# A change to a kernel

A Trainium2 kernel in Tile. Each change is traced through the code before it is run; then its result is given, and at the end why.

## The inputs

From the reference program:

~~~python
kernel_name = 'mk_perceiver_d4_seqx_r4_16a352'
~~~

The reference program's inputs, by name, type and shape:

~~~text
x: float32 [2, 64, 256]
ctx_768: float32 [2, 1024, 192]
mask_BxS2_bk0: bool [2, 1024]
L0_xattn_ln_x_g: float32 [192]
L0_xattn_ln_x_b: float32 [192]
L0_xattn_ln_l_g: float32 [256]
L0_xattn_ln_l_b: float32 [256]
L0_xattn_qn_g: float32 [64]
L0_xattn_kn_g: float32 [64]
L0_xattn_Wq: float32 [256, 256]
L0_xattn_Wkv: float32 [512, 192]
L0_xattn_Wlkv: float32 [512, 256]
L0_xattn_Wo: float32 [256, 256]
L0_xattn_bo: float32 [256]
L0_attn_Wq: float32 [256, 512]
L0_attn_Wkv: float32 [256, 128]
L0_attn_Wo: float32 [512, 256]
L0_attn_norm_w: float32 [256]
L0_attn_norm_b: float32 [256]
L0_attn_out_norm_w: float32 [256]
L0_attn_out_norm_b: float32 [256]
L0_ffn_router_w: float32 [8, 256]
L0_ffn_w1: float32 [8, 256, 512]
L0_ffn_w2: float32 [8, 512, 256]
L1_xattn_Wq: float32 [256, 256]
L1_xattn_bq: float32 [256]
L1_xattn_Wk: float32 [192, 256]
L1_xattn_bk: float32 [256]
L1_xattn_Wv: float32 [192, 256]
L1_xattn_bv: float32 [256]
L1_xattn_Wo: float32 [256, 256]
L1_xattn_bo: float32 [256]
L1_attn_W: float32 [32, 256]
L1_attn_b: float32 [32]
L1_ffn_gate_w: float32 [256, 8]
L1_ffn_w1: float32 [8, 256, 1024]
L1_ffn_b1: float32 [8, 1024]
L1_ffn_w2: float32 [8, 1024, 256]
L1_ffn_b2: float32 [8, 256]
L2_xattn_w_q: float32 [256, 1024]
L2_xattn_w_k: float32 [192, 1024]
L2_xattn_w_v: float32 [192, 1024]
L2_xattn_w_o: float32 [1024, 256]
L2_xattn_b_o: float32 [256]
L2_attn_qkv_w: float32 [256, 768]
L2_attn_qkv_b: float32 [768]
L2_attn_qn_scale: float32 [16]
L2_attn_qn_bias: float32 [16]
L2_attn_kn_scale: float32 [16]
L2_attn_kn_bias: float32 [16]
L2_attn_ttt_gate: float32 [256, 1024]
L2_attn_ttt_val: float32 [256, 1024]
L2_attn_ttt_proj: float32 [1024, 256]
L2_attn_proj_w: float32 [256, 256]
L2_attn_proj_b: float32 [256]
L2_ffn_router_w: float32 [8, 256]
L2_ffn_w_gate: float32 [8, 512, 256]
L2_ffn_w_up: float32 [8, 512, 256]
L2_ffn_w_down: float32 [8, 256, 512]
L3_xattn_Wq: float32 [256, 256]
L3_xattn_bq: float32 [256]
L3_xattn_Wk: float32 [192, 256]
L3_xattn_bk: float32 [256]
L3_xattn_Wv: float32 [192, 256]
L3_xattn_bv: float32 [256]
L3_xattn_W1: float32 [256, 512]
L3_xattn_b1: float32 [512]
L3_xattn_W2: float32 [512, 256]
L3_xattn_b2: float32 [256]
L3_attn_Wz: float32 [256, 256]
L3_attn_bz: float32 [256]
L3_attn_Wh: float32 [256, 256]
L3_attn_bh: float32 [256]
L3_ffn_Wg: float32 [256, 8]
L3_ffn_bg: float32 [8]
L3_ffn_W0: float32 [8, 256, 1024]
L3_ffn_b0: float32 [8, 1024]
L3_ffn_W1: float32 [8, 256, 1024]
L3_ffn_b1: float32 [8, 1024]
L3_ffn_W2: float32 [8, 1024, 256]
L3_ffn_b2: float32 [8, 256]
~~~

## The kernel

This version passes the check below. Parts that the changes do not touch are left out, as marked.

~~~python
from contextlib import ExitStack, contextmanager
import concourse.bass as bass
import concourse.tile as tile
from concourse import mybir
from concourse.masks import make_identity
from concourse._compat import with_exitstack
F32 = mybir.dt.float32
U8 = mybir.dt.uint8
BF16 = mybir.dt.bfloat16
U32 = mybir.dt.uint32
AF = mybir.ActivationFunctionType
ALU = mybir.AluOpType
# ... lines 13 to 35 left out
_SMALL = [("l0f", 8), ("l1f", 8), ("l2f", 8), ("l3f", 8), ("l1a", 32)]
def _places(columns):
    at, places = 0, {}
# ... lines 39 to 43 left out
COL, N_COL = _places(_COL)
SMALL, N_SMALL = _places(_SMALL)
@with_exitstack
def tile_perceiver(ctx: ExitStack, tc: tile.TileContext, i: dict, out: bass.AP):
    nc = tc.nc
    const = ctx.enter_context(tc.tile_pool(name="const", bufs=1))
    xpool = ctx.enter_context(tc.tile_pool(name="x", bufs=2))
    tok = ctx.enter_context(tc.tile_pool(name="tok", bufs=2))
    small = ctx.enter_context(tc.tile_pool(name="small", bufs=4))
    wpool = ctx.enter_context(tc.tile_pool(name="w", bufs=1))
    def stage_pool(**given):
        return tc.tile_pool(reuse_waits="tile", **given)
    psum_now = {"split": None, "scope": ctx.enter_context(ExitStack())}
    @contextmanager
    def psum(pairs, singles):
        if psum_now["split"] != (pairs, singles):
            scope = psum_now["scope"]
            scope.close()
            psum_now.update(
                split=(pairs, singles),
                a=scope.enter_context(stage_pool(name="ps_a", bufs=pairs, space=PSUM)),
                b=scope.enter_context(stage_pool(name="ps_b", bufs=singles, space=PSUM)),
            )
        yield
    def bank():
        return psum_now["b"].tile([P, 512], F32, tag="b", name="bank")
# ... lines 70 to 80 left out
    def evacuate_affine(dst, src, scale, bias):
        turn[0] ^= 1
        if turn[0]:
            nc.vector.tensor_scalar(dst, src, scale, bias, ALU.mult, ALU.add)
        else:
            nc.scalar.activation(dst, src, AF.Identity, bias=bias, scale=scale)
    def evacuate_bias(dst, src, bias):
# ... lines 88 to 90 left out
        else:
            nc.scalar.activation(dst, src, AF.Identity, bias=bias, scale=1.0)
    W_BUFS = {"w8": 6, "w4": 4, "w2": 6}
    def weight(name, index=None):
        src = i[name] if index is None else i[name][index]
# ... lines 96 to 98 left out
        tag = "w2" if size <= 2048 else "w4" if size <= 4096 else "w8"
# ... lines 100 to 115 left out
        at, n = ROW[name]
        return rows[:, at : at + n]
    def col(name, k=0):
        at, _ = COL[name]
        return cols[:, at + k : at + k + 1]
    def router(name, c):
        at, n = SMALL[name]
# ... lines 123 to 133 left out
    nc.gpsimd.affine_select(
        out=heads, in_=heads, pattern=[[-16, 8]], compare_op=ALU.is_ge, fill=0.0, base=0,
        channel_multiplier=1,
    )
    nc.gpsimd.affine_select(
        out=heads, in_=heads, pattern=[[16, 8]], compare_op=ALU.is_ge, fill=0.0, base=15,
# ... lines 140 to 149 left out
    place = const.tile([P, 1], F32, name="place")
    nc.gpsimd.iota(
        place, pattern=[[0, 1]], base=0, channel_multiplier=1,
# ... lines 153 to 156 left out
    for k in range(6, -1, -1):
        bit = bits[:, k : k + 1]
        nc.vector.tensor_scalar(bit, place, float(1 << k), None, ALU.is_ge)
        nc.vector.scalar_tensor_tensor(place, bit, -float(1 << k), place, ALU.mult, ALU.add)
# ... lines 161 to 174 left out
    def table_for(func, behind):
        nc.scalar.activation(junk, behind, func, scale=0.0)
    def rstd_of(var, n=1, then=None, bias=eps, scale=1.0):
        root, r = stat(n, "root"), stat(n, "rstd")
        nc.scalar.activation(root, var, AF.Sqrt, bias=bias, scale=scale)
# ... lines 180 to 199 left out
        for at in range(0, n, 4):
# ... lines 201 to 213 left out
    def residual(x, ps, bias=None):
# ... lines 215 to 222 left out
    def in_written_order(behind=None):
        traced = nc.cur_bb.bb.instructions
        first = len(traced)
        last = {}
        for ins in reversed(traced):
            if ins.engine == ET.PE:
                last[ET.PE] = ins
                break
        yield last
        def put_behind(ins, other):
            tc.add_manual_dep(
                ins, other.name,
                mybir.DependencyInfo(
                    mybir.DependencyClass.NoSync, mybir.DependencyReason.DATA
                ),
                reason="in_written_order",
            )
        for ins in nc.cur_bb.bb.instructions[first:]:
            if ins.engine in (ET.PE, ET.DVE, ET.Activation, ET.Pool):
                if ins.engine in last:
                    put_behind(ins, last[ins.engine])
                elif behind and ins.engine == ET.PE:
                    for other in behind.values():
                        if other.engine != ET.Pool:
                            put_behind(ins, other)
                last[ins.engine] = ins
    def keep_busy(n, ps=None):
        if ps is None:
            ps = bank()
        for _ in range(n):
            nc.tensor.matmul(ps[:, :D], ones, ctxA[:, 0, 0, :D], start=True, stop=True)
    waiting = []
# ... lines 255 to 259 left out
    def gate(xT, name, bias=None):
        ps = bank()
# ... lines 262 to 271 left out
        nc.scalar.activation(th, diff, AF.Tanh, scale=0.5)
        at = small.tile([P, 8], U32, tag="at", name="at")
# ... lines 274 to 284 left out
        ps = bank()
# ... lines 286 to 288 left out
        ps = bank()
        nc.tensor.matmul(ps[:, :D], cT, b2, start=True, stop=True)
        return residual(x, ps[:, :D])
    class Mix:
        def __init__(self, x, comb):
            self.x, self.comb = x, comb
# ... lines 295 to 303 left out
        ps = bank()
# ... lines 305 to 311 left out
    def context_values(ps, w, b, t, us=(0, 1)):
# ... lines 313 to 321 left out
    class NarrowKeys:
        def __init__(self, v_pool, bk):
            self.kT = {}
            self.v = v_pool.tile([P, NB, 2, 4, D], F32, name="n_v")
            self.bk = bk
        def room(self, pool, pieces):
            for c, b in pieces:
                self.kT[c, b] = pool.tile([P, 2, 512], F32, name=f"n_kT{c}{b}")
# ... lines 330 to 399 left out
    class NarrowKeysAhead(NarrowKeys):
        def evict_keys(self, dst, src, bias):
            nc.scalar.activation(dst, src, AF.Identity, bias=bias, scale=1.0)
        def evict_values(self, dst, src):
            nc.scalar.copy(dst, src)
    def steps(work, n=9):
        for _, _ in zip(range(n), work):
            pass
    PAIRS, OVER = 4, 4
    class Counting:
        def __init__(self, pool):
            def made(n, name):
                return pool.tile([P, n], F32, name=name)
            self.count = made(P, "count1")
            nc.gpsimd.iota(
                self.count, pattern=[[1, P]], base=1, channel_multiplier=0,
                allow_small_or_imprecise_dtypes=True,
            )
            self.upto = made(P, "upto")
            nc.gpsimd.affine_select(
                out=self.upto, in_=ones, pattern=[[1, P]], compare_op=ALU.is_ge, fill=0.0,
                base=0, channel_multiplier=-1,
            )
            p = made(1, "pcol")
            nc.gpsimd.iota(
                p, pattern=[[0, 1]], base=0, channel_multiplier=1,
                allow_small_or_imprecise_dtypes=True,
            )
            p32 = made(1, "pmod")
            for k, src in ((5, p), (6, p32)):
                nc.vector.scalar_tensor_tensor(
                    p32, bits[:, k : k + 1], -float(1 << k), src, ALU.mult, ALU.add
                )
            is_of = made(8, "is_of")
            nc.vector.tensor_scalar(is_of, iota8, p32, None, ALU.is_equal)
            self.first_of = is_of[:, :PAIRS]
            self.change = made(PAIRS, "change")
            nc.vector.tensor_tensor(
                self.change, is_of[:, PAIRS:], is_of[:, :PAIRS], ALU.subtract
            )
            self.p, self.p32 = p, p32
            self.less_sums = made(24, "less_sums")
        def router_sums(self):
# ... lines 443 to 455 stand in the diff
                return self.more.tile([P, n], F32, name="more_w")
            return wpool.tile([P, n], F32, tag=tag, bufs=W_BUFS[tag], name=f"{self.name}_w_sb")
        def keep(self, key, t, wide):
            self.at[key] = lambda c, f: t[:, c * wide + f.start : c * wide + f.stop]
        def load(self, r):
            for n in self.order:
                src = i[f"{self.name}_w{n}"]
                _, _, chunks, wide = src.shape
                for j in range(2):
                    t = self.room(self.place(r, n), chunks * wide)
                    nc.sync.dma_start(t, src[r + PAIRS * j].rearrange("p c f -> p (c f)"))
                    self.keep((r, j, n), t, wide)
        def fetch(self, j, n, index, pool):
# ... lines 469 to 475 stand in the diff
                t, None, src.rearrange("e p c f -> (e p) (c f)"),
                bass.IndirectOffsetOnAxis(ap=index[:, j : j + 1], axis=0),
                bounds_check=8 * P - 1, oob_is_err=False,
            )
            self.keep((OVER, j, n), t, wide)
    def quarter_tile(j):
        return slice(j * 32, j * 32 + 32), j
    class Level:
        def __init__(self, name, act, width, gated, least, biases=None, b2=None, bias=None):
            self.name, self.act, self.width, self.gated = name, act, width, gated
            self.least, self.step = least, 64 - least
            self.biases, self.b2, self.bias = biases, b2, bias
        def room_for_sums(self):
            low, high = slice(0, 512), slice(512, 1024)
            ps = two_banks()
            if self.width == 512:
                return [[(ps[:, low], 1, low, 0), (ps[:, high], 1, high, 1)]]
            if not self.gated:
                return [[(ps[:, low], 1, low, 0), (ps[:, high], 1, high, 1)]]
            other = two_banks()
# ... lines 496 to 505 left out
    def experts(level, x, shelf, pool, over_pool, fill):
        count, width, name = consts.count, level.width, level.name
# ... lines 508 to 516 left out
        def hidden(r, half, tiles):
            for part, n, f, _ in half:
                for c in range(2):
                    for s, j in tiles:
                        nc.tensor.matmul(
                            part[s], xg[r][:, c, s], shelf.at[r, j, n](c, f),
# ... lines 523 to 525 left out
        def add_biases(r, halves):
            for half in halves:
                for part, _, _, k in half:
# ... lines 529 to 533 left out
        def gates(r, half, h):
            if r not in prods:
                prods[r] = pool.tile([P, width], F32, name="m_prod", bufs=2)
            if not level.gated:
                for k, (part, _, _, _) in enumerate(half):
# ... lines 539 to 568 left out
        def out_of(r, ps, tiles):
            last = width // P - 1
            for f in range(last + 1):
                for s, j in tiles:
                    nc.tensor.matmul(
                        ps[s, :D], hT[r][:, f, s], shelf.at[r, j, 2](f, slice(0, D)),
                        start=(f == 0), stop=(f == last),
# ... lines 576 to 580 left out
            if level.b2 is not None:
                nc.tensor.matmul(acc, cT, level.b2, start=True, stop=False, skip_group_check=True)
        def scatter(r):
            nc.tensor.matmul(
                acc, from_slot[:, r], y[r], start=(r == 0 and level.b2 is None),
                stop=(r >= PAIRS - 1), skip_group_check=True,
            )
        def read_split(r):
            split[r] = nc.values_load(
                split_at[0:1, r : r + 1], engines=[ET.PE], min_val=0, max_val=1,
                skip_runtime_bounds_check_because="a comparison wrote it",
            )
        def by_tiles(r, behind, work):
            with tc.If(split[r] == 1) as shared:
                with in_written_order(behind):
                    work(level.tiles_of(True))
            with shared.Else():
                with in_written_order(behind):
                    work(level.tiles_of(False))
        with in_written_order() as done:
# ... lines 601 to 613 stand in the diff
            accumulate(ps[:, :8], [(xT[:, c, :], router(name, c)) for c in range(2)])
            lg, best = stat(8, "logits"), stat(8, "best")
            nc.vector.scalar_tensor_tensor(
                lg, consts.less_sums_of(name), mv[:, 0:1], ps[:, :8], ALU.mult, ALU.add
            )
            if level.bias is None:
                nc.vector.tensor_scalar(lg, lg, r_, None, ALU.mult)
            else:
                nc.vector.scalar_tensor_tensor(lg, lg, r_, level.bias, ALU.mult, ALU.add)
            nc.vector.max(best, lg)
            at = small.tile([P, 8], U32, tag="at", name="at")
            nc.vector.max_index(at, best, lg)
            atf = stat(8, "atf")
            nc.vector.tensor_copy(atf, at)
            first, second, mask = (pool.tile([P, 8], F32, name=f"m_m{k}") for k in range(3))
            nc.vector.tensor_scalar(first, iota8, atf[:, 0:1], None, ALU.is_equal)
            nc.vector.scalar_tensor_tensor(
                mask, iota8, atf[:, 1:2], first, ALU.is_equal, ALU.add
            )
            away = pool.tile([P, 8], F32, name="m_away")
# ... lines 634 to 636 left out
            nc.scalar.activation(th, diff, AF.Tanh, scale=0.5)
            fill(1)
            ps = bank()
            nc.tensor.matmul(ps[:, 8:16], ones, mask, start=True, stop=True)
            nc.tensor.matmul(ps[:, :8], consts.upto, mask, start=True, stop=False)
            nc.tensor.matmul(ps[:, :8], ident, away, start=False, stop=True)
            fill(2)
# ... lines 644 to 676 left out
            def owned(r):
# ... lines 678 to 680 left out
                nc.vector.tensor_scalar(
                    own[r], count, limit[:, r : r + 1], consts.change[:, r : r + 1],
                    ALU.is_gt, ALU.mult,
                )
                nc.vector.tensor_scalar(
                    own[r], own[r], consts.first_of[:, r : r + 1], None, ALU.add
# ... lines 687 to 707 left out
            more = pool.tile([P, 8], F32, name="m_more")
            any_over = small.tile([P, 1], U32, tag="any", name="any_over")
            most = stat(name="g_most")
            nc.vector.tensor_tensor(more, number, limit, ALU.subtract)
            nc.vector.tensor_reduce(most, more, AX.X, ALU.max)
# ... lines 713 to 729 left out
        def over_features():
            mine, upto_e, off = (pool.tile([P, 8], F32, name=f"m_n{k}") for k in range(3))
            nc.vector.tensor_scalar(mine, more, 32.0, None, ALU.is_gt)
            nc.vector.scalar_tensor_tensor(mine, more, 0.0, mine, ALU.is_gt, ALU.add)
# ... lines 734 to 742 left out
            index = small.tile([P, 4], U32, tag="index", name="index")
            nc.vector.tensor_scalar(index, expert, float(P), consts.p, ALU.mult, ALU.add)
# ... lines 745 to 751 left out
            place = stat(2, "place_over")
            for k, m in enumerate((first, second)):
                nc.vector.scalar_tensor_tensor(
                    mine, m, 1.0, off, ALU.mult, ALU.mult, accum_out=place[:, k : k + 1]
                )
            over, over_w, one_w = (
                pool.tile([P, P], F32, name=n) for n in ("over", "over_w", "one_w")
            )
            nc.vector.tensor_scalar(over, count, place[:, 0:1], None, ALU.is_equal)
            nc.vector.tensor_scalar(over_w, over, w[:, 0:1], None, ALU.mult)
            nc.vector.tensor_scalar(
                one_w, count, place[:, 1:2], w[:, 1:2], ALU.is_equal, ALU.mult
            )
            nc.vector.scalar_tensor_tensor(
                over, count, place[:, 1:2], over, ALU.is_equal, ALU.add
            )
            nc.vector.tensor_tensor(over_w, over_w, one_w, ALU.add)
            gather(OVER, over)
# ... lines 770 to 773 left out
            if level.biases is not None:
                own[OVER] = pool.tile([P, P], F32, name="own_over")
                nc.vector.tensor_scalar(
                    own[OVER].rearrange("p (k s) -> p k s", k=4),
                    expert.unsqueeze(2).to_broadcast([P, 4, 32]), consts.p32, None, ALU.is_equal,
                )
                add_biases(OVER, sums)
            for j in range(4):
                for n in (1, 0) if level.gated and width == 1024 else (1,):
                    shelf.fetch(j, n, index, over_pool)
# ... lines 784 to 787 left out
            return index
        def over_outputs(index):
            for k in range(turns):
                turn(OVER, k)
            po = bank()
            for j in range(4):
                shelf.fetch(j, 2, index, over_pool)
                out_of(OVER, po, [quarter_tile(j)])
            take_y(OVER, po)
            scatter(OVER)
        seen = done
        for h, half in enumerate(sums):
            by_tiles(0, seen, lambda tiles: hidden(0, half, tiles))
            with in_written_order() as seen:
# ... lines 802 to 804 left out
                if half is sums[-1]:
                    ways_back()
                    gather(1)
                    for k in range(turns):
                        if k == turns - 1:
                            fill(3)
                        turn(0, k)
                    sums = open_sums(1)
        for r in range(1, PAIRS):
            for h, half in enumerate(sums):
                by_tiles(r, seen, lambda tiles: hidden(r, half, tiles))
                with in_written_order() as seen:
                    gates(r, half, h)
                    if r == 1 and h == 0:
                        start_sum()
                    if h == len(sums) - 1:
                        if r + 1 < PAIRS:
                            gather(r + 1)
                        po = bank()
            by_tiles(r - 1, seen, lambda tiles: out_of(r - 1, po, tiles))
            with in_written_order() as seen:
                take_y(r - 1, po)
                for k in range(turns):
# ... lines 828 to 853 stand in the diff
    with psum(2, 4), stage_pool(name="l0x", bufs=1) as pool, stage_pool(
        name="l0x_prep", bufs=2
    ) as prep, in_written_order():
        xh = pool.tile([P, NB, 2, 4, CD + 1], F32, name="xh")
        cx_dram = i["ctx"].rearrange("p (b n t) d -> p b n t d", b=NB, n=2)
        wv = pool.tile([CH + 1, 2, D], F32, name="l0x_wv")
        m8 = pool.tile([P, NB, NK], U8, name="m8")
        wk = weight("l0x_wk")
        wlkv = weight("l0x_wlkv")
        wq = weight("l0x_wq")
        for b in range(NB):
            nc.sync.dma_start(ctxA[:, b], i["ctxA"][:, b])
            nc.sync.dma_start(ctxB[:, b], i["ctxB"][:, b])
            for t in (0, 2):
                for n in range(2):
                    nc.sync.dma_start(
                        xh[:, b, n, t : t + 2, :CD], cx_dram[:, b, n, t : t + 2, :]
                    )
        nc.sync.dma_start(m8, i["mask"].partition_broadcast(P))
        nc.sync.dma_start(wv[:CH], i["l0x_wv"])
        wo = weight("l0x_wo")
# ... lines 875 to 971 left out
        def turn_keys(g):
            n = 2 if g == LAT else 4
            for c in range(2):
# ... lines 975 to 979 left out
                if g == LAT:
                    nc.scalar.activation(kTl[:, c, :], ps[:, :P], AF.Copy, scale=col("l0x_kg"))
                    for h in range(2):
                        r = half[h]
                        nc.scalar.activation(
                            qx[r, c, :, r],
                            ps[r, P : 2 * P].rearrange("p (b q) -> p b q", b=NB),
                            AF.Copy, scale=gq[r],
                        )
                else:
                    b, t = groups[g]
                    nc.scalar.activation(
                        kT[:, c, b, :, t : t + 2, :],
                        ps.rearrange("p (n t k) -> p n t k", n=2, t=2),
                        AF.Copy, scale=col("l0x_kg"),
# ... lines 995 to 1028 left out
        def softmax(k):
            main, extra = sc[k]
            b, _ = k
# ... lines 1032 to 1041 left out
            for n, keys in enumerate((slice(0, NK), slice(NK, NK + P))):
                nc.scalar.activation(
                    p[k][:, keys], p[k][:, keys], AF.Exp, bias=neg[:, 0:1], scale=-1.0,
# ... lines 1045 to 1055 left out
        def weigh(k):
            b, _ = k
            po = bank()
            accumulate(
                po[:, : CD + 1],
# ... lines 1061 to 1063 left out
            nc.vector.tensor_scalar(u[k], po[:, : CD + 1], rinv[k], None, ALU.mult)
# ... lines 1065 to 1086 left out
        for part in range(2):
# ... lines 1088 to 1091 left out
        ps = bank()
# ... lines 1093 to 1122 left out
        for g in range(4):
# ... lines 1124 to 1127 left out
            if g < 3:
                fill = kv1.values_apart(g // 2, 2 * (g % 2))
                steps(fill, 1)
# ... lines 1131 to 1148 left out
            if g < 3:
                steps(fill)
# ... lines 1151 to 1176 left out
        ps = bank()
# ... lines 1178 to 1180 left out
    kv1.room(ahead1.enter_context(stage_pool(name="l1x_k", bufs=1)), pieces)
    fill = [kv1.keys(0, 0), kv1.keys(0, 1), kv1.keys(1, 0), kv1.values(1, 2)]
    steps(fill[0], 3)
    with psum(2, 4), stage_pool(name="l0a", bufs=1) as pool, in_written_order():
# ... lines 1185 to 1189 left out
        steps(fill[1], 2)
        ps = bank()
# ... lines 1192 to 1197 left out
        ps = features(xlT, wkv, 0, 1)
# ... lines 1199 to 1201 left out
        for j in range(2):
            ps = features(xlT, wq, 2 * j, 2)
            dst = qT[j].rearrange("p c t -> p (c t)")
            if j == 0:
                nc.vector.tensor_scalar(dst, ps[:, :D], 0.125, None, ALU.mult)
                steps(fill[0])
            else:
                nc.scalar.activation(dst, ps[:, :D], AF.Identity, scale=0.125)
        own = [slice(b * S, (b + 1) * S) for b in range(NB)]
        ps = bank()
# ... lines 1212 to 1246 left out
        steps(fill[1])
        steps(fill[2], 2)
# ... lines 1249 to 1262 left out
        for g in range(2):
            po = [bank() for n in range(2)]
            for b in range(NB):
                for n in range(2):
                    nc.tensor.matmul(
                        po[n][own[n], :D].rearrange("p (m t) -> p m t", m=2)[:, :, own[b]],
                        v[own[n], own[b]], pT[g][own[n], :, own[b]], start=True, stop=True,
                    )
            nc.scalar.copy(oT[g][own[0]].rearrange("p m t -> p (m t)"), po[0][own[0], :D])
            nc.vector.tensor_copy(oT[g][own[1]].rearrange("p m t -> p (m t)"), po[1][own[1], :D])
        ps = bank()
# ... lines 1274 to 1277 left out
        steps(fill[2], 1)
        steps(fill[3], 1)
# ... lines 1280 to 1283 left out
        nc.scalar.activation(r, mv[:, 1:2], AF.Sqrt, bias=eps, scale=1.0)
        steps(fill[2])
# ... lines 1286 to 1293 left out
    with psum(2, 4), stage_pool(name="l0f", bufs=2) as pool:
        with in_written_order():
            xl = layernorm(x, then=AF.Gelu)
            steps(fill[3], 1)
            xlT = turned_rows(xl)
            steps(fill[3])
# ... lines 1300 to 1310 left out
    def narrow_attention(pool, att, x, wq, bq, bv, kv, gap, tail=()):
# ... lines 1312 to 1320 left out
        at = COL[bq][0]
# ... lines 1322 to 1328 left out
        sc, p, total, pT, part = {}, {}, {}, {}, {}
        def queries(ps, c):
            for n in range(2):
                for h in range(2):
# ... lines 1333 to 1337 left out
                    else:
                        nc.scalar.activation(
                            dst, src, AF.Identity, bias=bq_own[:, 4 * h + k : 4 * h + k + 1],
                            scale=one,
                        )
        def scores(r, busy=0):
            for u in (2 * r, 2 * r + 1):
                b, c, t = units[u]
                sc[u] = two_banks()
                if u % 2 == 0:
                    keep_busy(busy, sc[u])
# ... lines 1349 to 1363 left out
        def exponentials(u):
            if u % 4 == 0:
                total[u // 4] = stat(4, "total")
            nc.scalar.activation(
                p[u], p[u], AF.Exp, bias=sc[u], scale=-1.0,
# ... lines 1369 to 1376 left out
        def turn(u, k, busy=0):
# ... lines 1378 to 1383 left out
            keep_busy(busy, ps)
# ... lines 1385 to 1399 left out
        def spread(g):
            rinv = stat(4, "rinv")
            nc.vector.reciprocal(rinv, total[g])
            wide = att.tile([P, 4, 32], F32, tag="wide", bufs=2, name="wide")
            nc.gpsimd.tensor_copy(wide, rinv.unsqueeze(2).to_broadcast([P, 4, 32]))
            return wide
        def weigh_into(po, g, kcs):
            b, c, _ = units[4 * g]
            for kc in kcs:
                for t in range(4):
                    nc.tensor.matmul(
                        po[32 * t : 32 * t + 32, :P],
# ... lines 1412 to 1414 left out
        def weigh(g, k, wide=None):
            po = bank()
            weigh_into(po, g, range(4 * k, 4 * k + 4))
            if k == 0:
                nc.tensor.transpose(po[:, P : 2 * P], wide.rearrange("p t d -> p (t d)"), ident)
            return po
        def first_half(g, po):
            part[g] = att.tile([P, 2 * P], F32, tag="part", bufs=1, name="part")
            nc.vector.tensor_copy(part[g], po[:, : 2 * P])
            own = part[g][:, P:]
            nc.gpsimd.tensor_tensor(own, own, parity, ALU.mult)
        def second_half(g, po):
            nc.vector.tensor_tensor(part[g][:, :P], po[:, :P], part[g][:, :P], ALU.add)
        def heads_of(g, weighed=None):
            b, c, _ = units[4 * g]
# ... lines 1430 to 1437 left out
        with in_written_order():
            steps(gap, 3)
            xlT = turned_rows(layernorm(x, then=AF.Exp))
            steps(gap)
# ... lines 1442 to 1448 left out
            for r in range(rounds):
                g, k = r // 2 - 1, r % 2
                mine, other = 2 * r, 2 * r + 1
                more = r + 1 < rounds
                if g >= 0 and k == 0:
                    wide = spread(g)
                exponentials(other)
                if more:
# ... lines 1457 to 1459 left out
                if g >= 0:
                    po = weigh(g, k, wide)
                    (second_half if k else first_half)(g, po)
                if more:
                    exponentials(mine + 2)
                    largest(other + 2)
                else:
                    wide = spread(g + 1)
# ... lines 1468 to 1474 left out
            part[g] = att.tile([P, 2 * P], F32, tag="part", bufs=1, name="part")
            ps = two_banks()
            nc.tensor.transpose(ps[:, :P], wide.rearrange("p t d -> p (t d)"), ident)
            nc.vector.tensor_tensor(part[g][:, P:], ps[:, :P], parity, ALU.mult)
            po = two_banks()
            weigh_into(po, g, range(8))
            steps(tail, 1)
            heads_of(g, po)
            steps(tail)
        return oT
    ahead = ExitStack()
    kv3 = NarrowKeysAhead(
        ahead.enter_context(stage_pool(name="l3x_v", bufs=1, side="right")), "l3x_bk"
    )
    kv3.wv = weight("l3x_wv")
    fill = [kv3.values_of(0, 0), kv3.values_of(0, 1), kv3.values(0, 2), kv3.values(1, 0)]
    with psum(3, 2), stage_pool(name="l1x", bufs=1) as pool, stage_pool(
        name="l1x_att", bufs=3
    ) as att:
        wq, wo = weight("l1x_wq"), weight("l1x_wo")
        oT = narrow_attention(
            pool, att, x, wq, "l1x_bq", "l1x_bv", kv1, kv1.keys(1, 1), fill[0]
        )
        ps = bank()
        accumulate(ps[:, :D], [(oT[:, c, :], wo[:, c, :]) for c in range(2)])
        x = residual(x, ps[:, :D], row("l1x_bo"))
    ahead1.close()
    consts = Counting(ctx.enter_context(stage_pool(name="counting", bufs=1)))
    bias_scope = ExitStack()
    l1f_bs = bias_scope.enter_context(stage_pool(name="l1f_bs", bufs=1)).tile(
        [64, 512], F32, name="l1f_bs"
    )
    shelf = Shelf(
        "l1f", (1, 2), lambda r, n: "more" if (r, n) in ((1, 2), (2, 1)) else "w8",
        bias_scope.enter_context(stage_pool(name="l1f_more", bufs=4)),
    )
    with psum(2, 4), stage_pool(name="l1a", bufs=1) as pool, in_written_order():
        steps(fill[0], 1)
        steps(fill[1], 2)
        xl = layernorm(x, then=AF.Exp)
        steps(fill[0])
        xlT = turned_rows(xl)
        ps = bank()
# ... lines 1518 to 1524 stand in the diff
            nc.gpsimd.memset(t, 0.0)
        rows_of = pool.tile([P, S], F32, name="l1a_rows")
        w = moved[0][:, 3 : 3 + 32]
        nc.vector.tensor_tensor(w, ps[:, :32], row("l1a_b"), ALU.add)
        nm, tot, ri = stat(name="l1a_nm"), stat(name="l1a_tot"), stat(name="l1a_ri")
# ... lines 1530 to 1535 stand in the diff
            first = moved[k][:, :width]
            four = bass.AP(
                tensor=first.tensor, offset=first.offset, ap=[first.ap[0], [1, width], [n, 4]]
            )
            terms = pool.tile([P, S, 4], F32, name="l1a_terms")[:, :width]
            nc.vector.tensor_tensor(
                terms, four, digit[:, k].unsqueeze(1).to_broadcast([P, width, 4]), ALU.mult
            )
            dst = rows_of if k == 2 else moved[k + 1][:, 12 * n : 12 * n + width]
            nc.vector.tensor_reduce(dst, terms, AX.X, ALU.add)
        own = [slice(b * S, (b + 1) * S) for b in range(NB)]
        bandT = pool.tile([P, P], F32, name="bandT")
        nc.gpsimd.memset(bandT, 0.0)
        turned = [bank() for b in range(NB)]
        for b in range(NB):
            nc.tensor.matmul(
                turned[b][own[b], :S], rows_of[own[b]], ident[own[b], own[b]],
                start=True, stop=True,
            )
        nc.vector.reciprocal(ri, tot)
        nc.scalar.copy(bandT[own[0], own[0]], turned[0][own[0], :S])
# ... lines 1557 to 1563 stand in the diff
    shelf.load(0)
    nc.sync.dma_start(l1f_bs, i["l1f_bs"])
    for r in range(1, PAIRS):
        shelf.load(r)
# ... lines 1568 to 1576 stand in the diff
        )
    bias_scope.close()
    with psum(2, 4), stage_pool(name="l2x", bufs=1) as pool, stage_pool(
        name="l2x_att", bufs=2
    ) as att, in_written_order():
        wq, wk, wv, wo = l2x_w
        crows = pool.tile([P, 16, CD + 1], F32, name="l2x_ctx")
        nc.sync.dma_start(crows[:, :, :CD], i["ctx"])
        nc.gpsimd.memset(crows[:, :, CD:], 1.0)
        qT = pool.tile([P, 8, P], F32, name="l2x_qT")
        qA = pool.tile([P, 8, NB, 2, S], F32, name="l2x_qA")
        qB = pool.tile([P, 8, NB, 2, S], F32, name="l2x_qB")
        oT = [pool.tile([P, P], F32, name=f"l2x_oT{j}") for j in range(8)]
        units = [(j, b) for j in range(8) for b in range(NB)]
        sc, mx, turned_mx, shifts, p, po, u, uT = {}, {}, {}, {}, {}, {}, {}, {}
        def queries(at):
            ps = features(xlT, wq, at, 4)
            dst = qT[:, at : at + 4, :].rearrange("p c t -> p (c t)")
            nc.vector.tensor_scalar(dst[:, :D], ps[:, :D], 0.125, None, ALU.mult)
            nc.scalar.activation(dst[:, D:], ps[:, D:], AF.Copy, scale=0.125)
        def through_keys(at, part):
# ... lines 1598 to 1653 left out
        def weigh(k, kcs):
            _, b = units[k]
            if kcs[0] == 0:
                po[k] = bank()
            for kc in kcs:
                nc.tensor.matmul(
                    po[k][:, : CD + 1], p[k][:, kc // 4, kc % 4, :], crows[:, b * 8 + kc, :],
                    start=(kc == 0), stop=(kc == 7),
                )
        def take_u(k):
            rinv = stat(name="rinv")
            nc.vector.reciprocal(rinv, po[k][:, CD : CD + 1])
            u[k] = att.tile([P, CD], F32, tag="u", name="l2x_u")
            nc.vector.tensor_scalar(u[k], po[k][:, :CD], rinv, None, ALU.mult)
# ... lines 1668 to 1699 left out
        last = kv3.values(1, 2)
        steps(last, 2)
        xlT = turned_rows(layernorm(x, then=AF.Exp))
        steps(last)
# ... lines 1704 to 1741 left out
    kv3.room(ahead.enter_context(stage_pool(name="l3x_k", bufs=1)), [(0, 0), (1, 0)])
    with psum(2, 4), stage_pool(name="l2t", bufs=1) as pool, stage_pool(
        name="l2t_ns", bufs=2
    ) as nsp:
# ... lines 1746 to 1750 left out
        LR, NS_STEPS, STEPS = 0.1, 5, 2
# ... lines 1752 to 1755 left out
        def act(tag, name, bufs=1):
# ... lines 1757 to 1796 left out
        with in_written_order():
            fill = [kv3.keys(0, 0), kv3.keys(0, 1)]
            steps(fill[0], 3)
            xlT = turned_rows(layernorm(x))
            psk = project(1)
            steps(fill[0])
# ... lines 1803 to 1805 left out
            steps(fill[1], 2)
# ... lines 1807 to 1809 left out
            steps(fill[1], 1)
# ... lines 1811 to 1813 left out
            steps(fill[1])
# ... lines 1815 to 1817 left out
        ps = bank()
# ... lines 1819 to 1828 left out
        def opened(w, inT, more=(), ps=None, feats=range(8)):
            if ps is None:
                ps = two_banks()
            for f in feats:
                terms = [(w[:, c, f * P : (f + 1) * P], inT[:, c, :]) for c in range(2)]
                terms += [(chunk(rows_, f), e) for rows_, e in more]
# ... lines 1835 to 1878 left out
        def over_features(dst, one, two, n=8):
            accumulate(dst, [(chunk(one, f), chunk(two, f)) for f in range(n)])
# ... lines 1881 to 1888 left out
        class Chain:
            def __init__(self, name, gram, m, part):
                self.name, self.m = name, m
                self.n = nsp.tile([P, P], F32, tag=f"{name}_n", bufs=1, name="ns_n0")
                nc.scalar.copy(self.n, gram)
                junk = nsp.tile([P, P], F32, tag="j", bufs=1, name="ns_junk")
                nc.vector.scalar_tensor_tensor(
                    junk, gram, 1.0, m, ALU.mult, ALU.mult, accum_out=part
                )
            def state(self):
                return nsp.tile([P, 3 * P], F32, tag=f"{self.name}_s", name="ns_s")
            def norm(self, part):
# ... lines 1901 to 1915 left out
                self.scale = inv
            def steps(self):
                for it in range(NS_STEPS):
                    last = it == NS_STEPS - 1
                    s = self.s
                    ps = bank()
                    nc.tensor.matmul(
                        ps[:, :P], s[:, P : 2 * P], s[:, 2 * P :], start=True, stop=True
                    )
                    pT = nsp.tile([P, P], F32, tag=f"{self.name}_p", name="ns_p")
                    ab = nsp.tile([P, P], F32, tag=f"{self.name}_ab", bufs=1, name="ns_ab")
                    nc.vector.scalar_tensor_tensor(
                        ab, s[:, 2 * P :], NS_B, eye_a, ALU.mult, ALU.add
                    )
                    nc.vector.scalar_tensor_tensor(pT, ps[:, :P], NS_C, ab, ALU.mult, ALU.add)
                    yield
                    n = P if last else 2 * P
                    ps = bank()
                    if it == 0:
                        nc.tensor.matmul(ps[:, P:n], pT, s[:, P:n], start=True, stop=True)
                        nc.tensor.transpose(ps[:, :P], pT, ident)
                    else:
                        nc.tensor.matmul(ps[:, :n], pT, s[:, :n], start=True, stop=True)
                    self.s = new = self.state()
                    nc.scalar.copy(new[:, :n], ps[:, :n])
                    self.c = new[:, :P]
                    yield
                    if last:
                        return
                    pa = new[:, P : 2 * P]
                    ps = bank()
                    nc.tensor.matmul(ps[:, :P], pT, pa, start=True, stop=True)
                    nc.tensor.matmul(ps[:, P : 2 * P], pa, pT, start=True, stop=True)
                    nc.scalar.copy(new[:, P:], ps[:, : 2 * P])
                    yield
# ... lines 1951 to 1956 left out
        for step in range(STEPS):
# ... lines 1958 to 1971 left out
            if past:
# ... lines 1973 to 1975 left out
                over_features(ps[:, :P], past[0]["hT"], hT)
# ... lines 1977 to 1990 left out
            if past:
                ps = bank()
                over_features(ps[:, :P], past[0]["yT"], dpT, 2)
# ... lines 1994 to 1999 left out
            part = nsp.tile([P, 3], F32, name="part")
            ps = bank()
            over_features(ps[:, :P], dpT, dpT, 2)
# ... lines 2003 to 2005 left out
            over_features(ps[:, :P], hT, hT)
# ... lines 2007 to 2012 left out
            for k, (name, sT) in enumerate((("va", svT), ("ga", sgT)), 1):
                ps = bank()
                over_features(ps[:, :P], sT, sT)
# ... lines 2016 to 2022 left out
            turns(*(c.steps() for c in chains))
            for name, ch in (("ev", chains[1]), ("eg", chains[2])):
# ... lines 2025 to 2027 left out
                nc.vector.tensor_scalar(e, ps[:, : 2 * P], ch.scale, None, ALU.mult)
# ... lines 2029 to 2032 left out
            nc.vector.tensor_scalar(y, ps[:, :D], chains[0].scale, None, ALU.mult)
            old["y"] = y
            if step + 1 < STEPS:
# ... lines 2036 to 2041 left out
                nc.vector.tensor_scalar(yT, ps[:, :D], chains[0].scale, None, ALU.mult)
# ... lines 2043 to 2046 left out
        one, two = past
        opened(w_gate, q_T, first_update, aq, range(3, 8))
        a = closed(aq, two["sg"], two["eg"][:, :P])
        bps = closed(opened(w_val, q_T, [(one["sv"], one["ev"][:, :P])]), two["sv"], two["ev"][:, :P])
        hT = act("h", "h")
        hidden(a, bps, act("sg1", "sig"), act("s", "s"), hT)
        ps = bank()
        for k, old in enumerate(past):
            over_features(chunk(ps, k), old["hT"], hT)
        cross = pool.tile([P, 2 * P], F32, tag="dpT", name="crosses")
        nc.vector.tensor_copy(cross, ps[:, : 2 * P])
        ps = bank()
        for c in range(2):
            accumulate(
                chunk(ps, c),
                [(w_proj[:, f, c * P : (c + 1) * P], chunk(hT, f)) for f in range(8)]
                + [(chunk(old["y"], c), chunk(cross, k)) for k, old in enumerate(past)],
            )
        oT = pool.tile([P, D], F32, tag="dp0", name="l2t_oT")
        nc.scalar.copy(oT, ps[:, :D])
        ps = bank()
# ... lines 2068 to 2087 stand in the diff
        wq, w1, w2, wz, wh = l3x_w
        oT = narrow_attention(
            pool, att, x, wq, "l3x_bq", "l3x_bv", kv3, kv3.keys(1, 1)
        )
        hT = [pool.tile([P, P], F32, name=f"l3x_hT{f}") for f in range(4)]
        with in_written_order():
            ps = [bank(), bank()]
            for c in range(2):
                for f in range(4):
                    nc.tensor.matmul(
                        ps[f % 2][:, f // 2 * P : (f // 2 + 1) * P],
                        w1[:, c, f * P : (f + 1) * P], oT[:, c, :],
                        start=(c == 0 and f < 2), stop=(c == 1), skip_group_check=True,
                    )
            for f in range(4):
                src = ps[f % 2][:, f // 2 * P : (f // 2 + 1) * P]
                if f % 2:
                    nc.scalar.activation(
                        hT[f], src, AF.Relu, bias=col("l3x_b1", f), scale=1.0
                    )
                else:
# ... lines 2109 to 2114 left out
    ahead.close()
    last_shelf.more = ctx.enter_context(stage_pool(name="l3f_more", bufs=6))
    last_shelf.load(1)
    last_const = ctx.enter_context(stage_pool(name="l3f_const", bufs=1))
    l3f_bs = last_const.tile([P, 512], F32, name="l3f_bs")
    nc.sync.dma_start(l3f_bs, i["l3f_bs"])
    with psum(2, 4), stage_pool(name="l3a", bufs=1) as pool:
        with in_written_order():
            xl = layernorm(x, then=AF.Sigmoid)
            keep_busy(3)
            xlT = turned_rows(xl)
            keep_busy(1)
# ... lines 2127 to 2136 left out
            for c in range(2):
                nc.scalar.activation(
                    z[:, c, :], psz[:, c * P : (c + 1) * P], AF.Sigmoid, bias=col("l3a_bz", c), scale=1.0
                )
                nc.scalar.activation(
                    a[:, c, :], psz[:, c * P : (c + 1) * P], AF.Sigmoid, bias=nbz[:, c : c + 1],
                    scale=-1.0,
# ... lines 2144 to 2155 left out
            keep_busy(7)
# ... lines 2157 to 2159 left out
            keep_busy(1)
            x = residual(x, ps[:, :D])
    last_shelf.load(2)
    last_shelf.load(3)
    with psum(2, 4), stage_pool(name="l3f", bufs=1) as pool:
        x = experts(
            Level("l3f", AF.Silu, 1024, True, 0, biases=l3f_bs, b2=l3f_b2, bias=row("l3f_bg")),
            x, last_shelf, pool, None, lambda k: keep_busy((1, 4, 2, 2)[k]),
        )
    nc.sync.dma_start(out, x)
def layout(inputs):
# ... lines 2171 to 2278 left out
    a["rows"] = np.concatenate([row[name] for name, _ in _ROW])
    by_head = lambda n: np.stack([np.tile(g[f"L2_attn_{m}_{n}"], 8) for m in ("qn", "kn")], axis=1)
    twice = lambda v: np.concatenate([v, v]).reshape(128, 1)
    col = {
# ... lines 2283 to 2292 left out
        "l2t_scale": by_head("scale"), "l2t_bias": by_head("bias"),
    }
    a["cols"] = np.concatenate([col[name] for name, _ in _COL], axis=1)
# ... lines 2296 to 2311 left out
~~~

## The check

Each version is built for the chip and then run in the instruction-level simulator with its race detector on. The run must end, and the outputs must be finite and agree with the reference within bounds. A version can fail by a data race, a semaphore race, a deadlock, NaN or inf, wrong values, a read of memory that it has not written, or a refusal by the build. The simulator fills memory that was never written with NaN and refuses most reads of bytes that still belong to an earlier tile. Tile gives a tile its slot at its first write; tiles of one tag take their slots in the order in which the code first writes them, while other ready work may be reordered; a deadlock over slots is found when the kernel is built.

## Change 1, to the kernel above

~~~diff
--- before.py
+++ after.py
@@ -443,13 +443,14 @@
             ps = bank()
             at = SMALL["l1f"][0]
             accumulate(ps[:, :24], [(ones, routers[:, c, at : at + 24]) for c in range(2)])
-            nc.vector.tensor_scalar(self.less_sums, ps[:, :24], -1.0, None, ALU.mult)
+            nc.scalar.activation(self.less_sums, ps[:, :24], AF.Copy, scale=-1.0)
         def less_sums_of(self, name):
             at = SMALL[name][0] - SMALL["l1f"][0]
             return self.less_sums[:, at : at + 8]
     class Shelf:
-        def __init__(self, name, order, place, more=None):
+        def __init__(self, name, order, place, more=None, over="more"):
             self.name, self.order, self.place, self.more = name, order, place, more
+            self.over = over
             self.at = {}
         def room(self, tag, n):
             if tag == "more":
@@ -469,7 +470,7 @@
             src = i[f"{self.name}_w{n}"]
             _, _, chunks, wide = src.shape
             if pool is None:
-                t = self.room("more", chunks * wide)
+                t = self.room(self.over, chunks * wide)
             else:
                 t = pool.tile([P, chunks * wide], F32, name=f"m_w{n}")
             nc.gpsimd.indirect_dma_start(
@@ -601,13 +602,13 @@
             ps = bank()
             for c in range(2):
                 nc.tensor.transpose(ps[:, c * P : (c + 1) * P], x[:, c * P : (c + 1) * P], ident)
-            fill(0)
             xT = tok.tile([P, 2, P], F32, tag="xT", name="xT")
             st, mv = stat(6, "bn_st"), stat(2, "bn_mv")
             nc.vector.bn_stats(st, x)
             nc.vector.bn_aggr(mv, st)
             nc.vector.tensor_copy(xT.rearrange("p c t -> p (c t)"), ps[:, :D])
             r_ = rstd_of(mv[:, 1:2], 1, level.act)
+            fill(0)
             xl = tok.tile([P, D], F32, tag="xl", name="xl")
             nc.vector.tensor_scalar(xl, x, mv[:, 0:1], r_, ALU.subtract, ALU.mult)
             ps = bank()
@@ -828,26 +829,29 @@
                     turn(r, k)
                 if r + 1 < PAIRS:
                     sums = open_sums(r + 1)
-                scatter(r - 1)
                 if r == PAIRS - 1:
-                    po = bank()
                     some = nc.values_load(
                         any_over[0:1, 0:1],
                         engines=[ET.PE, ET.Activation, ET.DVE, ET.Pool],
                         min_val=0, max_val=1,
                         skip_runtime_bounds_check_because="a comparison wrote it",
                     )
+                scatter(r - 1)
+        with tc.If(some == 0) as none:
+            pass
+        with none.Else():
+            with in_written_order(seen):
+                index = over_features()
+        po = bank()
         by_tiles(PAIRS - 1, seen, lambda tiles: out_of(PAIRS - 1, po, tiles))
-        with in_written_order():
+        with in_written_order() as seen:
             take_y(PAIRS - 1, po)
             scatter(PAIRS - 1)
-        given = None
-        for part in (lambda _: over_features(), over_outputs):
-            with tc.If(some == 0) as none:
-                pass
-            with none.Else():
-                with in_written_order():
-                    given = part(given)
+        with tc.If(some == 0) as none:
+            pass
+        with none.Else():
+            with in_written_order(seen):
+                over_outputs(index)
         return residual(x, acc)
     ahead1 = ExitStack()
     kv1 = NarrowKeysAhead(ahead1.enter_context(stage_pool(name="l1x_v", bufs=1)), "l1x_bk")
@@ -1518,7 +1522,6 @@
         accumulate(ps[:, :32], [(xlT[:, c, :], router("l1a", c)) for c in range(2)])
         steps(fill[1])
         steps(fill[2], 2)
-        consts.router_sums()
         steps_of = [1, 4, 16]
         moved = [pool.tile([P, 3 * n + S], F32, name=f"l1a_moved{n}") for n in steps_of]
         for t in moved:
@@ -1530,6 +1533,7 @@
         nc.vector.tensor_reduce(nm, w, AX.X, ALU.max, negate=True)
         nc.scalar.activation(w, w, AF.Exp, bias=nm, scale=1.0, accum_out=tot)
         steps(fill[2])
+        consts.router_sums()
         width = 32
         for k, n in enumerate(steps_of):
             width = min(width + 3 * n, S)
@@ -1557,7 +1561,6 @@
         nc.vector.tensor_copy(bandT[own[1], own[1]], turned[1][own[1], :S])
         ps = bank()
         nc.tensor.matmul(ps[:, :D], bandT, xl, start=True, stop=True)
-        steps(fill[3], 2)
         x_new = xpool.tile([P, D], F32, tag="x", name="x_new")
         nc.vector.scalar_tensor_tensor(x_new, ps[:, :D], ri, x, ALU.mult, ALU.add)
         x = x_new
@@ -1568,9 +1571,8 @@
     l2x_w = [weight(f"l2x_w{n}") for n in "qkvo"]
     with psum(2, 4), stage_pool(name="l1f", bufs=1) as pool:
         def fill_l1f(k):
-            if k == 0:
-                steps(fill[3])
-            keep_busy((1, 4, 2, 1)[k])
+            steps(fill[3], (0, 1, 1, 1)[k])
+            keep_busy((1, 1, 0, 1)[k])
         x = experts(
             Level("l1f", AF.Gelu, 1024, False, 32, biases=l1f_bs, b2=l1f_b2),
             x, shelf, pool, None, fill_l1f,
@@ -2068,20 +2070,23 @@
         accumulate(ps[:, :D], [(chunk(oT, c), w_out[:, c, :]) for c in range(2)])
         x = residual(x, ps[:, :D], row("l2t_pb"))
     kv3.room(ahead.enter_context(stage_pool(name="l3x_k2", bufs=1)), [(0, 1), (1, 1)])
-    shelf = Shelf("l2f", (1, 2), lambda r, n: "w8" if n == 1 else "w4")
+    more_scope = ExitStack()
+    shelf = Shelf(
+        "l2f", (1, 2), lambda r, n: "w8" if n == 1 else "w4" if r < 2 else "more",
+        more_scope.enter_context(stage_pool(name="l2f_more", bufs=4)),
+    )
     for r in range(PAIRS):
         shelf.load(r)
     l3x_w = [weight(n) for n in ("l3x_wq", "l3x_w1", "l3x_w2", "l3a_wz", "l3a_wh")]
-    last_shelf = Shelf("l3f", (1, 0, 2), lambda r, n: "more" if r % 2 else "w8")
+    last_shelf = Shelf("l3f", (1, 0, 2), lambda r, n: "more" if r % 2 else "w8", over="w8")
     last_shelf.load(0)
     with psum(2, 4), stage_pool(name="l2f", bufs=1) as pool:
         last = kv3.keys(1, 0)
         def fill_l2f(k):
-            if k < 3:
-                steps(last, (3, 1, 0)[k])
-            keep_busy((0, 4, 2, 1)[k])
+            steps(last, (0, 2, 1, 1)[k])
+            keep_busy((1, 0, 1, 1)[k])
         x = experts(Level("l2f", AF.Silu, 512, True, 32), x, shelf, pool, pool, fill_l2f)
-        steps(last)
+    more_scope.close()
     with psum(3, 2), stage_pool(name="l3x", bufs=1) as pool, stage_pool(
         name="l3x_att", bufs=3
     ) as att:
~~~

### Trace

1. Hunks in order.
- `router_sums`: the write of `less_sums` [P,24] moves from VectorE to a ScalarE `AF.Copy` with scale -1.0.
- `Shelf`: new field `over`, default "more"; `fetch` with `pool is None` uses it as its tag.
- `experts`: `fill(0)` now comes after `rstd_of`.
- Tail of `experts`: the `values_load` of `any_over` precedes `scatter(2)`. `over_features` runs in its own Else before `out_of(3)`, `po = bank()` follows it, and `over_outputs(index)` comes last.
- l1a: `consts.router_sums()` moves below the Exp; `steps(fill[3], 2)` is removed.
- l1f fill: steps (0,1,1,1), keep_busy (1,1,0,1).
- l2f: second weights for r≥2 go to a new pool `l2f_more`, bufs=4. l3f has `over="w8"`. The l2f fill takes (0,2,1,1), the trailing `steps(last)` is gone, and `more_scope.close()` is added.

2. `less_sums`. The operand is fp32 in PSUM, read by ScalarE, with fp32 SBUF output. ScalarE may read PSUM, and an immediate scale is an ordinary form. The value is -1 times the sum, as before. The first reader is `lg` in l1f, after l1a. In its new place the call opens its own local `ps = bank()`. The outer `ps` with the l1a logits was already consumed by `nc.vector.tensor_tensor(w, ps[:, :32], ...)`, and the outer name is not rebound by a method local. Closed.

3. `fill(0)` move. `ps` with the transposes is copied to `xT` by VectorE before the fill. In l1f and l2f `steps(work, 0)` is `zip(range(0), work)`; range comes first, so nothing is consumed from the generator. `keep_busy(0)` makes a bank tile that is never written, so it takes no slot at all.

4. Does `Shelf("l3f", over="w8")` run out of slots? w8 has 6 slots. r=0 puts n=1,0,2 times j=0,1 there, 6 tiles; r=1 goes to more, r=2 takes 6 w8 tiles, r=3 takes 6 more tiles. At `over_features` in the tail, `hidden(2)` and `out_of(2)` have been written (`by_tiles(r - 1, ...)` with r=3), so all six w8 tiles of r=2 have had their last reader. Overflow fetches are j=0..3 with n=1,0: 8 tiles into 6 slots. The seventh waits for the reader of j=0,n=1. Whether `hidden(OVER, ...)` stands inside the j loop is in lines left out (784 to 787). The old tag "more" of `l3f_more` also had 6 bufs for the same 8 tiles, so the demand against capacity is equal. The n=2 fetches, 4 tiles, come after. No w8 tile is requested later in the code. `last_shelf.load(0)` happens while `more` is None, but r=0 maps to "w8". Tile size is 2048 floats, 8 KiB, in either tag.

5. Same question for l1f, which keeps "more" with 4 bufs, now that the fetch comes before `out_of(3)`. The more tiles are (1,2) and (2,1), two each. (2,1) is read by `hidden(2)`, (1,2) by `out_of(1)`; both are over. r=3 sits in w8, so no more slot is still needed by `out_of(3)`. Overflow n=1 takes 4, then n=2 takes 4 after those reads. l2f fetches into `over_pool`, with tags untouched by the shelf.

6. Overflow state against round 3. `hT[3]` is filled by `turn(3, k)` before the Else and read by `out_of(3)` after it. The Else writes `xg[OVER]`, `own[OVER]`, sums, possibly `prods[OVER]`. `m_prod` has bufs=2, and `prods[2]` and `prods[3]` have been turned already. `hT[OVER]` is written by `turn(OVER, k)` in `over_outputs`, after `out_of(3)`. `from_slot[:, 3]` is still needed by `scatter(3)`; the overflow way back is indexed by OVER=4 (its writer is left out), a different slice.

7. PSUM. `acc` holds a single bank; `po` is created after the Else and first written in `by_tiles(3)`, so the Else sees only `acc` plus its transient banks out of 4. The pairs of sums for r=3 were read by gates before. For l3f the overflow sums need both pairs, and between the Else blocks only `po` is opened, a single. Two live tiles never share a bank, so `first_mm` clearing does not touch `acc`.
The `acc` order is scatter 0,1,2,3,OVER; `start` only at r=0 or at b2. A group continued after a `stop` is harmless on the chip, since `last_mm` behaves as 0x0 according to the Trainium skill's page PSUM — Partial Sum Buffer, and the `scatter` matmuls pass `skip_group_check=True`.

8. Conditional and register. `some` is loaded on PE, ACT, DVE and Pool before both Ifs; `any_over` is written much earlier in the main block. When `some == 0` neither Else runs; otherwise both do, so `index` and `sums` are written whenever they are read. `index` is a Python value returned from tracing and is always bound. `in_written_order(seen)` puts the first PE instruction behind earlier instructions of the last block: backward edges only, no cycle. The second `seen` comes from the take_y and scatter block, also earlier.

9. Do the generators finish? For l1f, `fill[3]` is `kv3.values(1, 0)`: formerly 2 steps then up to 9, now 1+1+1 = 3. For l2f, `keys(1, 0)`: formerly 3+1+0 then up to 9, now 2+1+1 = 4. The bodies are left out (330 to 399). Other uses: values in `steps(fill[3], 1)`, `steps(fill[3], 1)`, `steps(fill[3])` and `steps(last, 2)`, `steps(last)` are spaced as three; keys in `steps(fill[1], 2)`, 1, rest, and 3, rest, are spaced as four. These agree with 3 and 4, though a longer generator would leave part of `kv3.v` or `kT[0, 1]` unwritten. This remains the open risk.

10. Is `fill(3)` called just once? It stands under `half is sums[-1]` and `k == turns - 1`, once. A pair held by the generator from `fill(1)` to `fill(3)` sits beside the single pair of sums in l1f (ungated) and l2f (width 512): 2 of 2 pairs. `open_sums(1)` follows `fill(3)`, when the generator's pair can drain. `gates(0)` has released sums 0 too. Whether the left-out `turn` or `gather` takes a pair is not shown; 256 or 512 columns fit a single bank.

11. l2f shelf. n=2 is 4 chunks by 256 floats, 4 KiB. w4 receives r=0,1: 4 tiles in 4 slots; more receives r=2,3: 4 tiles in 4. w8 still gets 8 tiles then 6 of l3f, as before. The added space is 16 KiB beside kv3; l1f carries 32 KiB of its own more pool. The full total cannot be formed. `l2f_more` opens after `l3x_k2` and closes before `ahead.close()`, nested properly. All readers of it are within `experts`.

12. Weighing. No printed line gives a fault. The riskiest access is the read of `kv3.kT[0, 1]` in l3x without the trailing `steps(last)`; the counts 2+1+1 match the former 3+1. Next comes the w8 reuse by overflow, closed by `by_tiles(r - 1, seen, ...)` having read r=2. A pass is forecast; if it fails, unwritten keys or values, or SBUF space, are the likely ways.

Verdict before the run: it passes the check (chance of passing: 79 in 100).

### Result

The version passed the check. It also gave the right result on a Trainium2 chip.

## Why change 1 passed

A near version deadlocked:

~~~text
DeadlockException: Deadlock detected!
Tile more_w_6482 (needed by I-6436, BassTileConditionalBlock from kernel.py::839) is waiting for a slot of tag 'more_w' (without tag= or offset=, a tile's tag is its name) of pool 'l3f_more' (bufs=6); only 2 of that tag's slots are held (by more_w_5970, more_w_5972), but this control-flow block can't start until as many are free as its body uses.
If the tiles on a line above must be live at the same time, raise bufs= for their tag or give some of them another tag.
  line 2312, in kernel: with tile.TileContext(nc) as tc:
~~~

From that version to this one:

~~~diff
--- before.py
+++ after.py
@@ -449,6 +449,7 @@
             return self.less_sums[:, at : at + 8]
     class Shelf:
-        def __init__(self, name, order, place, more=None):
+        def __init__(self, name, order, place, more=None, over="more"):
             self.name, self.order, self.place, self.more = name, order, place, more
+            self.over = over
             self.at = {}
         def room(self, tag, n):
@@ -470,5 +471,5 @@
             _, _, chunks, wide = src.shape
             if pool is None:
-                t = self.room("more", chunks * wide)
+                t = self.room(self.over, chunks * wide)
             else:
                 t = pool.tile([P, chunks * wide], F32, name=f"m_w{n}")
@@ -2078,5 +2079,5 @@
         shelf.load(r)
     l3x_w = [weight(n) for n in ("l3x_wq", "l3x_w1", "l3x_w2", "l3a_wz", "l3a_wh")]
-    last_shelf = Shelf("l3f", (1, 0, 2), lambda r, n: "more" if r % 2 else "w8")
+    last_shelf = Shelf("l3f", (1, 0, 2), lambda r, n: "more" if r % 2 else "w8", over="w8")
     last_shelf.load(0)
     with psum(2, 4), stage_pool(name="l2f", bufs=1) as pool:
~~~

The change puts the first overflow block, `index = over_features()`, before `out_of(PAIRS - 1, po, tiles)`. Round 3's second weights are therefore still unread when the block must start.

For l3f, `lambda r, n: "more" if r % 2 else "w8"` puts all six tiles of round 3 in `more`. The n=1 and n=0 tiles have been read by `hidden`, but the two n=2 tiles have not. Of 6 slots, 4 are free, and the block fetches 4 × 2 = 8 tiles.

The near version fetched under `more`. Its message says "only 2 of that tag's slots are held" and gives the rule: the block "can't start until as many are free as its body uses". The two held tiles are likely those n=2 weights. Their reader comes after the block, so the wait closes on itself.

`over="w8"`, used in `t = self.room(self.over, chunks * wide)`, sends the fetches to the tag of rounds 0 and 2. By then `by_tiles(r - 1, seen, ...)` with r=3 has read round 2's n=2 tiles, so all 6 slots can be free.

In the kernel before the change, `more` was safe because `out_of(PAIRS - 1, ...)` stood ahead of both overflow blocks. l1f keeps `more`, but its round 3 lies in `w8`.

The trace in hindsight. The forecast was right. Step 4 decided it: all six w8 tiles of round 2 "have had their last reader". Beside that it says "so the demand against capacity is equal". That holds between the old kernel, where `out_of(3)` came first and all 6 slots of `more` could be free, and this one with w8. It does not hold for `more` in the new order: 2 of its 6 slots are held by round 3's n=2 weights, so 4 are free against 6 of w8. The step never asked why the tag changed, nor used the message's rule that a block needs its slots free before it starts.

Step 5 asked the right question for l1f and closed it correctly. Steps 9, 10 and 4 leaned on left-out lines; the counts of three and four in step 9 were inferred from spacing. The pass settles the doubts about generator steps that might not run, bank pairs and SBUF space.

To carry over. When a conditional block that allocates tiles moves ahead of a reader, count for each tag the slots whose last reader now comes after the block. By the message's rule, the slots of the tiles that the body allocates must all be free before the block starts.
